# A change to a kernel

A Trainium2 kernel in Tile for eight cores. Each change is traced through the code before it is run; then its result is given, and at the end why.

## The inputs

From the reference program:

~~~python
kernel_name = 'mk_seq_preln_d1_jaxref_r2_58f5d5'
~~~

The reference program's inputs, by name, type and shape, before any split over the cores:

~~~text
L0_attn_hidden_states: bfloat16 [4, 1024, 1024]
L0_attn_Wq: bfloat16 [1024, 1024]
L0_attn_bq: bfloat16 [1024]
L0_attn_Wk: bfloat16 [1024, 1024]
L0_attn_bk: bfloat16 [1024]
L0_attn_Wv: bfloat16 [1024, 1024]
L0_attn_bv: bfloat16 [1024]
L0_ffn_weight: bfloat16 [1024, 1024]
L0_ffn_scale_weight: bfloat16 [1024]
L0_ffn_bias: bfloat16 [1024]
~~~

## The kernel

This version passes the check below.

~~~python
import concourse.bass as bass
from concourse import mybir
from concourse.masks import make_identity
from concourse.libnrt import (
    PhysicalAddress,
    get_dma_mask_from_physical,
    logical_to_physical_core_id,
)
F32 = mybir.dt.float32
BF = mybir.dt.bfloat16
ALU = mybir.AluOpType
ACT = mybir.ActivationFunctionType
AX = mybir.AxisListType
GROUP = [list(range(8))]
HEADS = ("core_b", "hbm")
def input_shard_spec():
    return {
        "L0_attn_hidden_states": ("core_a", HEADS, None),
        "L0_attn_Wq": (None, HEADS),
        "L0_attn_Wk": (None, HEADS),
        "L0_attn_Wv": (None, HEADS),
        "L0_attn_bq": (HEADS,),
        "L0_attn_bk": (HEADS,),
        "L0_ffn_weight": (HEADS, None),
        "L0_ffn_scale_weight": (HEADS,),
    }
def kernel(tc, ins, outs):
    nc = tc.nc
    x = ins["L0_attn_hidden_states"]
    out = outs[0]
    P = 128
    with (
        tc.sbuf_pool(name="const", bufs=1) as cp,
        tc.sbuf_pool(name="work", bufs=1) as wp,
        tc.sbuf_pool(name="stream", bufs=3) as sp,
        tc.psum_pool(name="psum", bufs=2) as pp,
        tc.tile_pool(name="dram", bufs=1, space=bass.MemoryType.DRAM) as dp,
    ):
        def ps(tag, shape, dt, bufs):
            return pp.tile(shape, dt, name=tag, tag=tag, bufs=bufs)
        ident = cp.tile([P, P], BF, name="ident")
        make_identity(nc, ident[:])
        strip = cp.tile([P, 64], BF, name="strip")
        nc.vector.memset(strip[:], 0.0)
        for s in range(2):
            nc.vector.memset(strip[64 * s : 64 * s + 64, 31 + s : 32 + s], 1.0)
        pfx = cp.tile([32, 32], BF, name="pfx")
        forced = cp.tile([32, 256], F32, name="forced")
        iota1 = cp.tile([P, 64], BF, name="iota1")
        mhalf = cp.tile([P, 8], F32, name="mhalf")
        nc.vector.memset(mhalf[:], -0.5)
        warm = cp.tile([P, 8], F32, name="warm")
        nc.scalar.activation(warm[:], mhalf[:], ACT.Exp)
        W = {}
        for k in "qkv":
            W[k] = cp.tile([P, 8, 256], BF, name="w" + k)
        def load_w(k, eng=nc.sync):
            eng.dma_start(out=W[k][:], in_=ins["L0_attn_W" + k].rearrange("(a p) c -> p a c", p=P))
        xo = [[cp.tile([P, 1024], BF, name=f"xo{p}{t}") for t in range(2)] for p in range(2)]
        for p in range(2):
            for t in range(2):
                nc.sync.dma_start(out=xo[p][t][:], in_=x[p, t * P : (t + 1) * P, :])
        load_w("q")
        brow = cp.tile([P, 2, 2], BF, name="brow")
        with nc.allow_non_contiguous_dma(reason="small bias columns"):
            nc.sync.dma_start(out=brow[:, 0, :], in_=ins["L0_attn_bq"].rearrange("(m p) -> p m", p=P))
            nc.sync.dma_start(out=brow[:, 1, :], in_=ins["L0_attn_bk"].rearrange("(m p) -> p m", p=P))
        bcol = cp.tile([P, 2, 2], F32, name="bcol")
        bvb = cp.tile([P, 1024], BF, name="bvb")
        fbb = cp.tile([P, 1024], BF, name="fbb")
        scl_b = cp.tile([P, 2], BF, name="scl_b")
        scl = cp.tile([P, 2], F32, name="scl")
        with nc.allow_non_contiguous_dma(reason="scale columns"):
            nc.sync.dma_start(out=scl_b[:], in_=ins["L0_ffn_scale_weight"].rearrange("(a p) -> p a", p=P))
        wn = sp.tile([P, 2, 1024], BF, name="wn", tag="t4", bufs=3)
        nc.sync.dma_start(out=wn[:], in_=ins["L0_ffn_weight"].rearrange("(t p) c -> p t c", p=P))
        def ln_stats(src):
            st = sp.tile([P, 2, 6], F32, name="st")
            for c in range(2):
                nc.vector.bn_stats(st[:, c, :], src[:, c * 512 : (c + 1) * 512])
            mv = sp.tile([P, 2], F32, name="mv")
            nc.vector.bn_aggr(mv[:], st[:])
            rs2 = sp.tile([P, 1], F32, name="rs2")
            nc.vector.tensor_scalar(mv[:, 1:2], mv[:, 1:2], 1e-5, None, op0=ALU.add)
            nc.gpsimd.tensor_tensor(rs2[:], mv[:, 1:2], mhalf[:, 0:1], op=ALU.pow)
            return mv, rs2
        def ln_apply(src, dst, st, eng=nc.vector):
            mv, rs2 = st
            eng.tensor_scalar(dst, src, mv[:, 0:1], rs2[:, 0:1], op0=ALU.subtract, op1=ALU.mult)
        def transpose8(src, dst3, eng):
            tp = ps("tp", [P, 8, P], BF, 2)
            for a in range(8):
                nc.tensor.transpose(tp[:, a, :], src[:, a * P : (a + 1) * P], ident[:])
            if eng == 2:
                nc.scalar.copy(dst3[:, 0:4], tp[:, 0:4])
                nc.vector.tensor_copy(dst3[:, 4:8], tp[:, 4:8])
            elif eng == 0:
                nc.vector.tensor_copy(dst3, tp[:])
            else:
                nc.scalar.copy(dst3, tp[:])
        QK = sp.tile([P, 8, 1024], BF, name="QK", tag="QK", bufs=1)
        KA1 = cp.tile([65, 4, 1024], BF, name="KA1")
        QAs = [[QK[0:65, 2 * m : 2 * m + 2, :] for m in range(2)],
               [W[k][0:65].rearrange("p a c -> p (a c)").rearrange("p (h q) -> p h q", h=2) for k in "qk"]]
        KAs = [QK[0:65, 4:8, :], KA1[:]]
        pts = [[cp.tile([P, 4, 2, P], BF, name=f"pt{t}{i}") for i in range(2)] for t in range(2)]
        VAs = [cp.tile([P, 8, 4, 65], BF, name=f"VA{i}") for i in range(2)]
        gblk = [cp.tile([P, P], BF, name=f"gblk{i}") for i in range(2)]
        def vkeys(j):
            return slice(j * P - 64, j * P + 64)
        def big(name):
            return sp.tile([P, 8, 1024], BF, name=name, tag="big", bufs=3)
        xnT = {}
        QT = [wp.tile([P, 2, 1024], BF, name=f"QT{i}") for i in range(2)]
        KT = [wp.tile([P, 2, 1024], BF, name=f"KT{i}") for i in range(2)]
        ul = {}
        q2s = [None, None]
        nmx = [wp.tile([P, 4, 8], BF, name=f"nmx{i}") for i in range(2)]
        def group(arm):
            root = arm.logical - arm.logical % 4
            return arm.logical % 4, [logical_to_physical_core_id(root + d) for d in range(4)]
        def ports(src, dst):
            return get_dma_mask_from_physical(src, dst)
        def spread(jobs, ns):
            for arm in tc.SwitchCoreId([mybir.EngineType.Pool], n=128):
                r, peers = group(arm)
                me = int(arm) % 128
                pas = [PhysicalAddress.from_phys(q) for q in peers]
                waits = []
                for sem, dst, pieces, acquire in jobs:
                    srcs = [pieces(d) for d in range(4)]
                    if srcs[0] is srcs[1]:
                        mask = ports(me, me)
                        for q in peers:
                            mask &= ports(me, q)
                        ts = [bass.RemoteDMATransfer(
                            dma_engine_mask=mask, src=srcs[0],
                            dsts=[bass.Dst(dst(r), rid=pa.rid, pnc=pa.pnc, write_sem=sem.sem) for pa in pas])]
                        inc = 4 * bin(mask).count("1")
                    else:
                        ts = []
                        inc = 0
                        for d in range(4):
                            ts.append(bass.RemoteDMATransfer(
                                dma_engine_mask=ports(me, peers[d]) & (0x1111 << d), src=srcs[d],
                                dst=bass.Dst(dst(r), rid=pas[d].rid, pnc=pas[d].pnc, write_sem=sem.sem)))
                            inc += bin(ports(peers[d], me) & (0x1111 << r)).count("1")
                    tcc.remote_dma_fused(ts)
                    waits.append((sem, inc, acquire))
                for sem, inc, acquire in waits:
                    tcc.wait_inc(sem, inc, acquire=acquire if isinstance(acquire, list) else [acquire],
                                 expected_ns=ns)
        def keep_warm(src, n):
            acc = ps("sc", [P, 512], F32, 2)
            for _ in range(n):
                nc.tensor.matmul(acc[:], ident[:], src, start=True, stop=True)
        xns = {}
        def own_stats(p, t):
            xns[p, t] = ln_stats(xo[p][t][:])
        def own_apply(p, t):
            xn = sp.tile([P, 1024], BF, name="xn", tag="xn", bufs=2)
            ln_apply(xo[p][t][:], xn[:], xns[p, t])
            xns[p, t] = xn
        def share_x(p):
            jobs = []
            for t in range(2):
                stg = sp.tile([P, 8, P], BF, name="stg", tag="stg", bufs=3)
                transpose8(xns[p, t][:], stg[:], 1 - t)
                jobs.append((xsem[2 * p + t], lambda r, t=t: xnT[p, t][:, r, :, :], lambda d, v=stg[:]: v, xnT[p, t][:]))
            spread(jobs, 7000)
        def scale_w():
            nc.scalar.copy(scl[:], scl_b[:])
            for t in range(2):
                nc.scalar.activation(wn[:, t, :], wn[:, t, :], ACT.Copy, scale=scl[:, t : t + 1])
        def share_w():
            jobs = []
            for t in range(2):
                stg = sp.tile([P, 8, P], BF, name="stg", tag="stg", bufs=3)
                transpose8(wn[:, t, :], stg[:], 1)
                jobs.append((wsem[t], lambda r, t=t: wTd[r // 2][:, 2 * (r % 2) + t, :, :], lambda d, v=stg[:]: v,
                             [wTd[0][:], wTd[1][:]]))
            spread(jobs, 8000)
        def proj(p, k, bi, dst):
            for o in range(4):
                t, m = (o % 2, o // 2) if k == "k" else (o // 2, o % 2)
                if True:
                    acc = ps("mm", [P, 512], F32, 2)
                    accv = acc[:].rearrange("p (r q) -> p r q", q=P)
                    for a in range(8):
                        nc.tensor.matmul(accv, W[k][:, a, m * P : (m + 1) * P], xnT[p, t][:, :, a, :],
                                         start=a == 0, stop=a == 7)
                        if k == "k" and p and a % 2 and a < 7:
                            yield
                    tv = dst[:, m, :].rearrange("p (r u q) -> p u r q", u=2, q=P)[:, t]
                    nc.scalar.activation(tv, accv, ACT.Identity, bias=bcol[:, bi, m : m + 1])
                    if k == "q":
                        qv = q2s[p][:, m, :].rearrange("p (r u q) -> p u r q", u=2, q=P)[:, t]
                        nc.scalar.activation(qv, accv, ACT.Square, bias=bcol[:, bi, m : m + 1])
                    yield
        def alloc_q2(p):
            q2s[p] = sp.tile([P, 2, 1024], BF, name="q2", tag="t4", bufs=3)
        def do_q(p):
            return proj(p, "q", 0, QT[p])
        def qa(p, m):
            for s in range(2):
                nc.sync.dma_start(out=QAs[p][m][0:64, s, :], in_=QT[p][64 * s : 64 * s + 64, m, :])
        def do_k(p):
            return proj(p, "k", 1, KT[p])
        def ka(p, m):
            for s in range(2):
                nc.sync.dma_start(out=KAs[p][0:64, 2 * m + s, :], in_=KT[p][64 * s : 64 * s + 64, m, :])
        def do_v(p):
            for j in range(8):
                acc = ps("mm", [P, 512], F32, 2)
                for a in range(8):
                    for s in range(2):
                        blk = (7 * s if j == 0 else j - 1 + s)
                        lo = 64 * s if j == 0 else 64 - 64 * s
                        nc.tensor.matmul(acc[64 * s : 64 * s + 64, 0:256], xnT[p, blk % 2][:, blk // 2, a, lo : lo + 64],
                                         W["v"][:, a, :], start=a == 0, stop=a == 7)
                nc.scalar.copy(VAs[p][:, j, :, 0:64], acc[:, 0:256].rearrange("p (h d) -> p h d", d=64))
                yield
        def pass1(p, ms=(0, 1)):
            for m in ms:
                for i in range(4):
                    accs = [ps("sc", [P, 512], F32, 2), ps("gs", [P, 512], F32, 2)]
                    for bb in range(2):
                        b = 2 * i + bb
                        for s in range(2):
                            q = QT[p][64 * s : 64 * s + 64, m, b * P : (b + 1) * P]
                            o = accs[s][:, bb * 256 : (bb + 1) * 256]
                            kk = KT[p][64 * s : 64 * s + 64, m, :]
                            if b == 0:
                                nc.tensor.matmul(o[:, 64:256], q, kk[:, 0:192], start=True, stop=True)
                                nc.tensor.matmul(o[:, 0:64], q, kk[:, 0:64], start=True, stop=True)
                            elif b == 7:
                                nc.tensor.matmul(o[:, 0:192], q, kk[:, 832:1024], start=True, stop=True)
                                nc.tensor.matmul(o[:, 192:256], q, kk[:, 960:1024], start=True, stop=True)
                            else:
                                nc.tensor.matmul(o, q, kk[:, b * P - 64 : b * P + 192], start=True, stop=True)
                    for s in range(2):
                        nc.vector.tensor_reduce(nmx[p][:, 2 * m + s, 2 * i : 2 * i + 2],
                                                accs[s][:].rearrange("p (b k) -> p b k", k=256),
                                                axis=AX.X, op=ALU.max, negate=True)
                    yield
                maxrow(p, m)
        def maxrow(p, m):
            tpm = ps("tp", [P, 8, P], BF, 2)
            nc.tensor.transpose(tpm[0:16, 0, :], nmx[p][:, 2 * m : 2 * m + 2, :].rearrange("p h b -> p (h b)"),
                                ident[:])
            nmT = sp.tile([16, P], BF, name="nmT", bufs=4)
            nc.vector.tensor_copy(nmT[:], tpm[0:16, 0, :])
            nmTs[p, m] = nmT
        nmTs = {}
        def put_max(p, m):
            nc.sync.dma_start(out=QAs[p][m][64:65, :, :].rearrange("o h (b q) -> o (h b) q", q=P),
                              in_=nmTs[p, m][:])
        def pass2(p, h, t):
            VA = VAs[p]
            QA, KA = QAs[p][h // 2], KAs[p]
            pt = pts[t][h % 2]
            for i in range(2):
                acc = ps("sc", [P, 512], F32, 2)
                for c in range(4):
                    b = 4 * i + 2 * (c // 2) + t
                    j = b + c % 2
                    o = acc[:, c * P : (c + 1) * P]
                    q = QA[:, h % 2, b * P : (b + 1) * P]
                    ks = min(max(j * P - 64, 0), 896)
                    nc.tensor.matmul(o, KA[:, h, ks : ks + P], q, start=True, stop=True)
                pv2 = pt[:].rearrange("p a k q -> p (a k q)")[:, i * 512 : (i + 1) * 512]
                if i == t:
                    e = slice(0, P) if t == 0 else slice(3 * P, 4 * P)
                    f = slice(P, 4 * P) if t == 0 else slice(0, 3 * P)
                    hp = slice(64 * t, 64 * t + 64)
                    nc.scalar.activation(pv2[hp, e], acc[hp, e], ACT.Exp, scale=0.125)
                    nc.scalar.activation(pv2[:, f], acc[:, f], ACT.Exp, scale=0.125)
                else:
                    nc.scalar.activation(pv2, acc[:], ACT.Exp, scale=0.125)
            yield
            pvb = ps("mm", [P, 512], F32, 2)
            pv = pvb[:, 0:260].rearrange("p (b d) -> p b d", d=65)
            for r in range(4):
                b = 2 * r + t
                for c in range(2):
                    j = (b + c) % 8
                    nc.tensor.matmul(pv[:, r, :], pt[:, r, c, :], VA[:, j, h, :], start=c == 0, stop=c == 1)
            if p not in ul:
                ul[p] = sp.tile([P, 8, 256], BF, name=f"ul{p}", tag="ul", bufs=1)
            rv = sp.tile([P, 4, 1], F32, name="rv")
            nc.vector.reciprocal(rv[:], pv[:, :, 64:65])
            nc.vector.tensor_tensor(rv[:], rv[:], byt(nmk[:, p, :, h], t), op=ALU.mult)
            nc.vector.tensor_tensor(byt(ul[p][:], t)[:, :, h * 64 : h * 64 + 64], pv[:, :, 0:64],
                                    rv[:].to_broadcast([P, 4, 64]), op=ALU.mult)
            yield
        def byt(v, t):
            return v.rearrange("p (r u) c -> p r u c", u=2)[:, :, t]
        def norms():
            n2 = wp.tile([32, 256], F32, name="n2")
            acc = ps("mm", [P, 512], F32, 2)
            k = 0
            for p in range(2):
                for m in range(2):
                    for c in range(4):
                        o = 8 * c + 4 * p + 2 * m
                        nc.tensor.matmul(acc[0:32, 0:256], strip[:, 31 - o : 63 - o],
                                         q2s[p][:, m, c * 256 : (c + 1) * 256], start=k == 0, stop=k == 15)
                        k += 1
            nc.scalar.copy(n2[:], acc[0:32, 0:256])
            return n2
        idf = cp.tile([64, 64], F32, name="idf")
        rkT = wp.tile([P, 2, 8, 4, 1], BF, name="rkT")
        nmk = wp.tile([P, 2, 8, 4, 1], F32, name="nmk")
        def topk(n2):
            nw = [wp.tile([32, 256], F32, name=f"nw{i}") for i in range(2)]
            def rounds(src, dst):
                for r in range(8):
                    nc.vector.max(dst[:, r * 8 : r * 8 + 8], src[:])
                    if r < 7:
                        nc.vector.match_replace(nw[r % 2][:], dst[:, r * 8 : r * 8 + 8], src[:], -1.0)
                        src = nw[r % 2]
                    yield
            c64 = wp.tile([32, 64], F32, name="c64")
            yield from rounds(n2, c64)
            tc1 = ps("gs", [P, 512], F32, 2)
            nc.tensor.transpose(tc1[0:64, 0:32], c64[:], idf[0:32, 0:32])
            cT = wp.tile([64, 4, 4, 8], F32, name="cT")
            nc.vector.tensor_copy(cT[:], tc1[0:64, 0:32].rearrange("k (c r) -> k c r", r=8).unsqueeze(2)
                                  .to_broadcast([64, 4, 4, 8]))
            tc2 = ps("gs", [P, 512], F32, 2)
            cand = tc2[0:32, 0:256]
            for c in range(4):
                nc.tensor.transpose(cand[:, 64 * c : 64 * c + 64],
                                    cT[:, c].rearrange("k q r -> k (q r)"), idf[:])
            yield
            m8 = wp.tile([32, 64], F32, name="m8")
            yield from rounds(cand, m8)
            mask = nw[0]
            nc.vector.scalar_tensor_tensor(mask[:], n2[:], m8[:, 61:62], forced[:], op0=ALU.is_ge, op1=ALU.max)
            rank = nw[1]
            nc.vector.tensor_tensor_scan(rank[:], mask[:], mask[:], 0.0, op0=ALU.add, op1=ALU.max)
            cnt = wp.tile([32, 1], BF, name="cnt")
            nc.vector.tensor_copy(cnt[:], rank[:, 255:256])
            acc = ps("gs", [P, 512], F32, 2)
            nc.tensor.matmul(acc[0:32, 0:1], pfx[:], cnt[:], start=True, stop=True)
            off = wp.tile([32, 1], F32, name="off")
            nc.vector.tensor_copy(off[:], acc[0:32, 0:1])
            nc.vector.scalar_tensor_tensor(rank[:], rank[:], off[:, 0:1], mask[:], op0=ALU.add, op1=ALU.mult)
            rk = wp.tile([32, 256], BF, name="rk")
            nc.vector.scalar_tensor_tensor(rk[:], rank[:], 64.0, rank[:], op0=ALU.is_le, op1=ALU.mult)
            tpr = ps("tp", [P, 8, P], BF, 2)
            for f in range(2):
                nc.tensor.transpose(tpr[:, f, 0:32], rk[:, f * P : (f + 1) * P], ident[0:32, 0:32])
            for p in range(2):
                nc.vector.tensor_copy(rkT[:, p, :, :, 0].rearrange("q (c f) h -> q f c h", f=2),
                                      tpr[:, 0:2, 0:32].rearrange("q f (c u h) -> q u f c h", u=2, h=4)[:, p])
            nc.vector.tensor_scalar(nmk[:], rkT[:], 0.0, None, op0=ALU.is_equal)
            yield
        Ss = {}
        def onehot(p, m, eng):
            hs = slice(2 * m, 2 * m + 2)
            if p not in Ss:
                Ss[p] = sp.tile([P, 8, 4, 64], BF, name=f"S{p}", tag="S", bufs=1)
            eng.tensor_tensor(Ss[p][:, :, hs], rkT[:, p, :, hs].to_broadcast([P, 8, 2, 64]),
                              iota1[:].unsqueeze(1).unsqueeze(1).to_broadcast([P, 8, 2, 64]), op=ALU.is_equal)
        STs = {}
        def qtok(p, m):
            tpq = ps("tp", [P, 8, P], BF, 2)
            for b in range(8):
                nc.tensor.transpose(tpq[:, b, :], QT[p][:, m, b * P : (b + 1) * P], ident[:])
            Qk = sp.tile([P, 8, P], BF, name="Qk", bufs=4)
            nc.scalar.copy(Qk[:], tpq[:])
            Qks[p, m] = Qk
            yield
        Qks = {}
        def late(i):
            if not lates:
                lates.append(sp.tile([P, 8, 1024], BF, name="late", tag="QK", bufs=1))
            return lates[0][:, i, :]
        lates = []
        def s_t(p, S, m):
            tps = ps("tp", [P, 8, P], BF, 2)
            for b in range(8):
                nc.tensor.transpose(tps[:, b, :], S[:, b, 2 * m : 2 * m + 2, :].rearrange("p h g -> p (h g)"),
                                    ident[:])
            if p:
                ST = late(6 + m).rearrange("p (a q) -> p a q", q=P)
            else:
                ST = sp.tile([P, 8, P], BF, name="ST", bufs=2)[:]
            nc.scalar.copy(ST, tps[:])
            return ST
        def global_a(p, m):
            S = Ss[p]
            Qk = Qks[p, m]
            qg = ps("mm", [P, 512], F32, 2)
            for b in range(8):
                nc.tensor.matmul(qg[:, 0:128], Qk[:, b, :],
                                 S[:, b, 2 * m : 2 * m + 2, :].rearrange("p h g -> p (h g)"),
                                 start=b == 0, stop=b == 7)
            QgT = sp.tile([P, 64], BF, name="QgT", bufs=2)
            for s in range(2):
                nc.vector.tensor_copy(QgT[64 * s : 64 * s + 64, :], qg[64 * s : 64 * s + 64, 64 * s : 64 * s + 64])
            yield
            ST = s_t(p, S, m)
            yield
            gm = sp.tile([P, 2], F32, name="gm", bufs=2)
            accs = []
            for n in range(2):
                acc = ps("gs", [P, 512], F32, 2)
                accs.append(acc)
                for s in range(2):
                    hp = slice(64 * s, 64 * s + 64)
                    nc.tensor.matmul(acc[hp, :], QgT[hp, :], KT[p][hp, m, n * 512 : (n + 1) * 512],
                                     start=True, stop=True)
                nc.vector.tensor_reduce(gm[:, n : n + 1], acc[:], axis=AX.X, op=ALU.max)
            gn = sp.tile([P, 1], F32, name="gn", bufs=2)
            nc.vector.tensor_scalar(gn[:], gm[:, 0:1], gm[:, 1:2], -0.125, op0=ALU.max, op1=ALU.mult)
            yield
            Pg = sp.tile([P, 1024], BF, name="Pg", bufs=2)
            gs = sp.tile([P, 2], F32, name="gs", bufs=2)
            for n in range(2):
                nc.scalar.activation(Pg[:, n * 512 : (n + 1) * 512], accs[n][:], ACT.Exp, bias=gn[:, 0:1],
                                     scale=0.125, accum_out=gs[:, n : n + 1])
            yield
            tpg = ps("tp", [P, 8, P], BF, 2)
            for j in range(8):
                if j == 0:
                    for s in range(2):
                        nc.tensor.transpose(tpg[64 * s : 64 * s + 64, 0, :], Pg[:, 960 * s : 960 * s + 64], ident[:])
                else:
                    nc.tensor.transpose(tpg[:, j, :], Pg[:, vkeys(j)], ident[:])
            PgT = sp.tile([P, 8, P], BF, name="PgT", bufs=2)
            nc.scalar.copy(PgT[:], tpg[:])
            gt = sp.tile([P, 1], F32, name="gt", bufs=2)
            nc.vector.tensor_tensor(gt[:], gs[:, 0:1], gs[:, 1:2], op=ALU.add)
            gr = sp.tile([P, 1], F32, name="gr", bufs=2)
            nc.vector.reciprocal(gr[:], gt[:])
            yield
            gc = ps("mm", [P, 512], F32, 2)
            for j in range(8):
                nc.tensor.matmul(gc[:, 0:128].rearrange("p (h d) -> p h d", d=64), PgT[:, j, :],
                                 VAs[p][:, j, 2 * m : 2 * m + 2, 0:64], start=j == 0, stop=j == 7)
            gb2 = gblk2[p][m]
            for s in range(2):
                hp = slice(64 * s, 64 * s + 64)
                nc.vector.tensor_scalar(gb2[hp, hp], gc[hp, hp], gr[hp, :], None, op0=ALU.mult)
            STs[p, m] = (ST, gb2)
            yield
        gblk2 = [gblk, [cp.tile([P, P], BF, name=f"gblkb{i}") for i in range(2)]]
        xbv = xo
        def addb():
            for p in range(2):
                for t in range(2):
                    nc.gpsimd.tensor_tensor(xbv[p][t][:], xo[p][t][:], bvb[:], op=ALU.add)
                    yield
        def combine(p, t):
            snd = sp.tile([P, 4, 256], BF, name="snd", tag="stg", bufs=3)
            for m in range(2):
                ST, gb2 = STs[p, m]
                sc = ps("mm", [P, 512], F32, 2)
                for r in range(4):
                    nc.tensor.matmul(sc[:, r * P : (r + 1) * P], ST[:, 2 * r + t, :], gb2[:], start=True, stop=True)
                nc.vector.tensor_tensor(snd[:, :, m * P : (m + 1) * P], sc[:].rearrange("p (b f) -> p b f", f=P),
                                        byt(ul[p][:], t)[:, :, m * P : (m + 1) * P], op=ALU.add)
                yield
            spread([(csem[2 * p + t], lambda r: rcv[p][t][:, r, :], lambda d: snd[:, d, :], rcv[p][t][:])], 4000)
        wT = []
        def prep_w():
            for i in range(2):
                wT.append(sp.tile([P, 4, 8, P], BF, name=f"wT{i}", tag="xnT", bufs=4))
                nc.sync.dma_start(out=wT[i][:], in_=wTd[i][:])
        def ffn_in(p, j):
            x1t = late(j)
            eng = nc.vector if p else nc.gpsimd
            eng.tensor_tensor(x1t, rcv[p][j][:].rearrange("p r f -> p (r f)"), xbv[p][j][:], op=ALU.add)
            yield
            st = ln_stats(x1t)
            yield
            xn2 = sp.tile([P, 1024], BF, name="xn2", tag="xn", bufs=2)
            if p:
                ln_apply(x1t, xn2[:], st)
            else:
                mv, rs2 = st
                nb = sp.tile([P, 1], F32, name="nb")
                nc.vector.tensor_scalar(nb[:], mv[:, 0:1], rs2[:, 0:1], -1.0, op0=ALU.mult, op1=ALU.mult)
                nc.scalar.activation(xn2[:], x1t, ACT.Identity, bias=nb[:, 0:1], scale=rs2[:, 0:1])
            ffst[p, j] = [xn2]
            yield
            x1b = sp.tile([P, 1024], F32, name="x1b", tag="t4", bufs=3)
            nc.gpsimd.tensor_tensor(x1b[:], x1t, fbb[:], op=ALU.add)
            ffst[p, j].append(x1b)
            yield
        ffst = {}
        obs = {}
        NEAR = (5, 6, 7)
        def ffn_tile(p, j):
            xn2 = ffst[p, j][0]
            x2T = late(2 + j).rearrange("p (a q) -> p a q", q=P)
            transpose8(xn2[:], x2T, 2 if p else 1 - j)
            yield
            ob = late(4 + j).rearrange("p (h c) -> p h c", c=512)
            obs[p, j] = ob
            for hf in range(2):
                acc = ps("mm" if (p, j, hf) == (0, 1, 0) else "gs", [P, 512], F32, 2)
                hs = slice(hf * 512, (hf + 1) * 512)
                for a in range(8):
                    nc.tensor.matmul(acc[:].rearrange("p (o q) -> p o q", q=P), x2T[:, a, :], wT[hf][:, :, a, :],
                                     start=a == 0, stop=a == 7)
                    if a % 2 and a < 7:
                        yield
                nc.vector.tensor_tensor(ob[:, hf, :], acc[:], ffst[p, j][1][:, hs], op=ALU.add)
                yield
        def send(p, j, hf, part=(1, 0)):
            hs = slice(hf * 512, (hf + 1) * 512)
            k = 4 * p + 2 * j + hf
            for arm in tc.SwitchCoreId([mybir.EngineType.Pool, mybir.EngineType.SP], n=128):
                r = arm.logical % 8
                root = arm.logical - r
                dst = logical_to_physical_core_id(root)
                if r and 1 in part:
                    pa = PhysicalAddress.from_phys(dst)
                    tcc.remote_dma(land[k][:, r - 1, :] if k in NEAR else land[k][r], obs[p, j][:, hf, :], remote_sem=osem[k], pid=pa.pnc,
                                   routing_id=pa.rid, dma_engine_mask=ports(int(arm) % 128, dst))
                elif not r and 0 in part:
                    inc = sum(bin(ports(logical_to_physical_core_id(root + o), dst)).count("1") for o in range(1, 8))
                    nc.sync.dma_start(out=out[p][j * P : (j + 1) * P, hs], in_=obs[p, j][:, hf, :])
                    tcc.wait_inc(osem[k], inc, acquire=[land[k][:]])
                    for g in range(2):
                        o = out[2 * g + p].rearrange("(r u q) c -> u r q c", r=4, u=2)[j]
                        lo = 1 - g
                        if k in NEAR:
                            nc.sync.dma_start(out=o[lo:, :, hs].rearrange("r q c -> q r c"),
                                              in_=land[k][:, 4 * g + lo - 1 : 4 * g + 3, :])
                        else:
                            nc.sync.dma_start(out=o[lo:, :, hs], in_=land[k][4 * g + lo : 4 * g + 4])
        def sends(p, j):
            for hf in range(2):
                send(p, j, hf)
        def run(*gens):
            gens = [iter(g) for g in gens]
            while gens:
                for g in list(gens):
                    if next(g, END) is END:
                        gens.remove(g)
        def chain(*gens):
            for g in gens:
                yield from g
        def call(f, *a):
            f(*a)
            yield
        def idle(n):
            for _ in range(n):
                yield
        END = object()
        def step(order):
            for o in order:
                if isinstance(o, tuple):
                    send(*o)
                else:
                    next(o, END)
        def late_loads():
            nc.sync.dma_start(out=bvb[:], in_=ins["L0_attn_bv"][:].partition_broadcast(P))
            nc.sync.dma_start(out=fbb[:], in_=ins["L0_ffn_bias"][:].partition_broadcast(P))
        wTd = [dp.tile([P, 4, 8, P], BF, name=f"wTd{i}") for i in range(2)]
        rcv = [[wp.tile([P, 4, 256], BF, name=f"rcv{p}{m}") for m in range(2)] for p in range(2)]
        land = [wp.tile([P, 7, 512], BF, name=f"land{k}") if k in NEAR else dp.tile([8, P, 512], BF, name=f"land{k}")
                for k in range(8)]
        for p in range(2):
            for t in range(2):
                xnT[p, t] = sp.tile([P, 4, 8, P], BF, name=f"xnT{p}{t}", tag="xnT", bufs=4)
        def setup():
            nc.vector.tensor_copy(idf[:], ident[0:64, 0:64])
            nc.vector.memset(pfx[:], 0.0)
            for c in (8, 16, 24):
                nc.vector.tensor_tensor(pfx[:, c:32], pfx[:, c:32], ident[0:32, 0 : 32 - c], op=ALU.add)
            nc.vector.memset(forced[:], 0.0)
            nc.vector.memset(forced[:, 255:256], 1.0)
            nc.vector.memset(forced[0:24, 255:256], 0.0)
            nc.vector.memset(forced[0:8, 0:1], 1.0)
            nc.gpsimd.iota(iota1[:], pattern=[[1, 64]], base=1, channel_multiplier=0,
                           allow_small_or_imprecise_dtypes=True)
            nc.vector.tensor_copy(bcol[:], brow[:])
            for p in range(2):
                nc.gpsimd.memset(KAs[p][64:65, :, :], 1.0)
            for i in range(2):
                nc.gpsimd.memset(pts[0][i][64:128, 0, 0, :], 0.0)
                nc.gpsimd.memset(pts[1][i][0:64, 3, 1, :], 0.0)
            for t in VAs:
                nc.gpsimd.memset(t[:, :, :, 64:65], 1.0)
            for t in gblk:
                nc.gpsimd.memset(t[:], 0.0)
            for t in gblk2[1]:
                nc.gpsimd.memset(t[:], 0.0)
        with (
            tc.manual_schedule(engines={mybir.EngineType.Pool, mybir.EngineType.SP}),
            tc.collective(replica_groups=GROUP, shared_outs=[t[:] for t in (*xnT.values(), *rcv[0], *rcv[1], *land, *wTd)], sems=18,
                          alternate_barrier_sems=True) as tcc,
        ):
            xsem, csem, osem = tcc.sems[0:4], tcc.sems[4:8], tcc.sems[8:16]
            wsem = tcc.sems[16:18]
            alloc_q2(0)
            alloc_q2(1)
            with tc.manual_schedule(engines={mybir.EngineType.DVE, mybir.EngineType.PE, mybir.EngineType.Activation}):
                own_stats(0, 0)
                own_stats(0, 1)
                own_apply(0, 0)
                own_apply(0, 1)
                share_x(0)
                keep_warm(xo[0][0][:, 0:512], 8)
                own_stats(1, 0)
                own_stats(1, 1)
                own_apply(1, 0)
                own_apply(1, 1)
                scale_w()
                share_x(1)
                setup()
                q0 = do_q(0)
                next(q0)
                load_w("k", nc.scalar)
                load_w("v", nc.scalar)
                run(q0)
                share_w()
                for m in range(2):
                    qa(0, m)
                run(do_q(1))
            late_loads()
            run(addb())
            n2 = norms()
            with tc.manual_schedule(engines={mybir.EngineType.DVE}):
                tk = topk(n2)
                for _ in range(9):
                    next(tk)
                k0, k1, v0 = do_k(0), do_k(1), do_v(0)
                next(k0)
                next(k0)
                next(tk)
                run(k0)
                for m in range(2):
                    ka(0, m)
                for _ in range(8):
                    next(tk)
                    next(v0)
                run(qtok(0, 0))
                run(v0)
                run(tk)
            with tc.manual_schedule(engines={mybir.EngineType.DVE, mybir.EngineType.PE, mybir.EngineType.Activation}):
                prep_w()
                pa, pb, kq = pass1(0, (0,)), pass1(0, (1,)), k1
                oh = {(p, m): call(onehot, p, m, nc.vector) for p in range(2) for m in range(2)}
                pm = {(p, m): call(put_max, p, m) for p in range(2) for m in range(2)}
                qt = {(p, m): qtok(p, m) for p in range(2) for m in range(2)}
                u = {(t, h): pass2(0, h, t) for t in range(2) for h in range(4)}
                a0, a1, a2, a3 = (u[0, h] for h in range(4))
                b0, b1, b2, b3 = (u[1, h] for h in range(4))
                g0, g1 = global_a(0, 0), global_a(0, 1)
                c0, c1 = combine(0, 0), combine(0, 1)
                def late_ka():
                    for m in range(2):
                        ka(1, m)
                        qa(1, m)
                v = do_v(1)
                step([pa, kq, kq, pa, kq, kq, qt[0, 1], pa, kq, kq, pa, kq, kq, pa, pm[0, 0], oh[0, 0], pb, kq, g0, g0, pb, kq,
                      g0, oh[0, 1], kq, kq, g0, a0, g1, g1, pb, kq, kq, g0, pb, kq, kq, g1, g1, v, pb, pm[0, 1], call(late_ka),
                      a1, g1, a0, g0, v, a2, a1, g1, a3, v, a2, a3, c0, c0, c0])
                pa, pb = pass1(1, (0,)), pass1(1, (1,))
                ffi = {(p, t): ffn_in(p, t) for p in range(2) for t in range(2)}
                fft = {(p, t): ffn_tile(p, t) for p in range(2) for t in range(2)}
                e, f, y, k = (fft[p, t] for p in range(2) for t in range(2))
                h0, h1, i0, i1 = (ffi[p, t] for p in range(2) for t in range(2))
                g0, g1 = global_a(1, 0), global_a(1, 1)
                step([oh[1, 0], h0, b0, qt[1, 0], pa, v, b1, g0, b0, pa, v, qt[1, 1], b1, pa, v, b2, pa, b2, pa, pm[1, 0], b3,
                      g0, g0, v, g0, h0, b3, c1, h0, c1, c1, oh[1, 1], h0, h1, v, g0, e, g1])
                a0, a1, a2, a3 = (pass2(1, h, 0) for h in range(4))
                b0, b1, b2, b3 = (pass2(1, h, 1) for h in range(4))
                d0, d1 = combine(1, 0), combine(1, 1)
                w = call(keep_warm, wT[0][:, 0, 0:4, :], 12)
                step([pb, e, e, g0, g1, pb, e, e, a0, (0, 0, 0, [1]), pb, e, e, a0, h1, pb, e, e, (0, 0, 1, [1]), h1, h1,
                      pb, pm[1, 1], (0, 0, 0, [0]), (0, 0, 1, [0]), g1, g1, a1, f, g1, a2, a1, f, f, g1, f, f, (0, 1, 0), a3, a2, a3, d0, d0, d0,
                      b0, f, b1, b0, f, b2, b1, f, b3, b2, f, (0, 1, 1), b3, d1, d1, d1,
                      i0, i0, i0, i0, w, y, y, y, i1, i1, y, y, (1, 0, 0), i1, i1, y, y, k, y, y, (1, 0, 1),
                      k, k, k, k, (1, 1, 0), k, k, k, k, (1, 1, 1), k])
~~~

## The check

Each version is built for the chip and then run in the instruction-level simulator with its race detector on. The run must end, and the outputs must be finite and agree with the reference within bounds. A version can fail by a data race, a semaphore race, a deadlock, NaN or inf, wrong values, a read of memory that it has not written, or a refusal by the build. The simulator fills memory that was never written with NaN and refuses most reads of bytes that still belong to an earlier tile. Tile gives a tile its slot at its first write; tiles of one tag take their slots in the order in which the code first writes them, while other ready work may be reordered; a deadlock over slots is found when the kernel is built.

## Change 1, to the kernel above

~~~diff
--- before.py
+++ after.py
@@ -668,14 +668,14 @@
                 e, f, y, k = (fft[p, t] for p in range(2) for t in range(2))
                 h0, h1, i0, i1 = (ffi[p, t] for p in range(2) for t in range(2))
                 g0, g1 = global_a(1, 0), global_a(1, 1)
-                step([oh[1, 0], h0, b0, qt[1, 0], pa, v, b1, g0, b0, pa, v, qt[1, 1], b1, pa, v, b2, pa, b2, pa, pm[1, 0], b3,
-                      g0, g0, v, g0, h0, b3, c1, h0, c1, c1, oh[1, 1], h0, h1, v, g0, e, g1])
+                step([oh[1, 0], h0, b0, qt[1, 0], pa, v, b1, g0, b0, pa, v, qt[1, 1], b1, pa, v, h0, b2, pa, g0, b2, g0, g0, h0,
+                      pa, pm[1, 0], oh[1, 1], b3, v, g1, pb, b3, c1, e, pb, c1, c1, h0, h1, e, e, v, g0])
                 a0, a1, a2, a3 = (pass2(1, h, 0) for h in range(4))
                 b0, b1, b2, b3 = (pass2(1, h, 1) for h in range(4))
                 d0, d1 = combine(1, 0), combine(1, 1)
                 w = call(keep_warm, wT[0][:, 0, 0:4, :], 12)
-                step([pb, e, e, g0, g1, pb, e, e, a0, (0, 0, 0, [1]), pb, e, e, a0, h1, pb, e, e, (0, 0, 1, [1]), h1, h1,
-                      pb, pm[1, 1], (0, 0, 0, [0]), (0, 0, 1, [0]), g1, g1, a1, f, g1, a2, a1, f, f, g1, f, f, (0, 1, 0), a3, a2, a3, d0, d0, d0,
+                step([pb, e, e, (0, 0, 0, [1]), a0, h1, g1, pb, e, e, h1, h1, a0, g0, e, e, (0, 0, 1, [1]), f, g1, pb, pm[1, 1],
+                      (0, 0, 0, [0]), (0, 0, 1, [0]), g1, a1, f, f, g1, a1, a2, f, f, (0, 1, 0), g1, a3, a2, a3, d0, d0, d0,
                       b0, f, b1, b0, f, b2, b1, f, b3, b2, f, (0, 1, 1), b3, d1, d1, d1,
                       i0, i0, i0, i0, w, y, y, y, i1, i1, y, y, (1, 0, 0), i1, i1, y, y, k, y, y, (1, 0, 1),
                       k, k, k, k, (1, 1, 0), k, k, k, k, (1, 1, 1), k])
~~~

### Trace

1. The diff, hunk by hunk.
- First `step` list: `h0` (second to fourth calls), `g0`, `oh[1, 1]`, `b2`, `b3`, `pa`, `e`, `pb` and `g1` move. Touched: tags "sc", "gs", "mm", "tp", the "QK" tag through `late(...)`, and DVE, PE and Activation order.
- Second `step` list: `pb`, `e`, `f`, `g0`, `g1`, `h1`, `a0`, `a1` and the sends `(0, 0, hf, ...)` move. Touched: `late(2..7)`, `obs`, `osem[0..1]`. Shapes and semaphore amounts are unaltered.

2. Call counts. `global_a` has six yields: `g0` now runs 4+1 times in the first list and once in the second; `g1` runs once, then five times. `pass1` needs five calls: `pa` gets 5, `pb` 2+3, and `pm[1, 0]` and `pm[1, 1]` follow the fifth. `ffn_in` needs four calls, and `h0` gets 4. `onehot` for `[1, 1]` precedes the first `g1`, which reads `Ss[1]`. No name is read before Python creates it.

3. The sends. `ffn_tile` yields once for the transpose, then four times per half. `e` runs three times in the first list, then twice; call 5 writes `ob[:, 0, :]`, and `(0, 0, 0, [1])` follows. Four more calls reach 9, then `(0, 0, 1, [1])` follows. `ffst[0, 0][1]` is appended by `h0` call 4, before `e` call 5. This closes.

4. Next, the tag "QK". `QK = sp.tile(..., tag="QK", bufs=1)` holds `QAs[0]` (`QK[0:65, 2 * m : 2 * m + 2, :]`) and `KAs[0]` (`QK[0:65, 4:8, :]`). `late` allocates its own tile under `tag="QK", bufs=1`. One slot means that the late tile's first write waits for the last access to `QK`. The readers are `pass2(0, h, t)`, in its first part: `nc.tensor.matmul(o, KA[:, h, ks : ks + P], q, ...)`. The last is the first call of `b3 = pass2(0, 3, 1)`.

5. First write of the late tile: `h0` call 1, `eng.tensor_tensor(x1t, ...)` on gpsimd. It precedes `b0` in both versions. Does that alone block? Pool stops there, but the scores of `b0` to `b3` use PE and Activation, with DVE reductions between them, and need no later Pool result. The wait on Pool alone can end.

6. Which instruction on another engine then waits for that Pool add? `h0` call 2 is `ln_stats(x1t)`, with `nc.vector.bn_stats(st[:, c, :], src[...])` on DVE. The old list has `... pm[1, 0], b3, g0, g0, v, g0, h0, b3 ...`, so call 2 came after the first `b3`, with every QK reader already ahead of it. The new list has `... pa, v, h0, b2, pa, g0, b2, g0, g0, h0, pa, pm[1, 0], oh[1, 1], b3 ...`. Now `bn_stats` stands before the first calls of both `b2` and `b3`. DVE, PE and Activation are all under `tc.manual_schedule`, so their order is the written one, and the Trainium skill's PSUM page describes VectorE's queue as strict FIFO.

7. Does the first call of `b3` need DVE work behind that `bn_stats`? The "sc" tag has two slots. After `h0` call 2, `b2` takes sc tiles A and B, read by Exp on Activation. The next `pa` is `pass1`'s fourth trip (i=3), which takes sc tile C and a gs tile; C is read by `nc.vector.tensor_reduce(nmx[p][...], accs[s]...)`, on DVE behind `bn_stats`. `b3` then takes D and E. D can use the slot of B, but E needs that of C, which only this reduction frees. The second half of the `b3` scores (i=1) therefore cannot be written, and it reads `QK`.

8. The circle: DVE `bn_stats` waits for the Pool add; the add waits for QK's slot; the slot waits for the `b3` score matmul into E; that waits for C's release; C waits for `tensor_reduce`, queued on DVE behind `bn_stats`. No step depends on timing.

9. A second circle is possible through Activation. `g0` call 2 runs `s_t(1, ...)`, where `ST = late(6 + m)...` and `nc.scalar.copy(ST, tps[:])`. It now precedes the Exps of `b3`, and also waits for QK's slot. A `b3` Exp queued on Activation behind this copy frees D. `b3`'s matmuls themselves need only A, B and C, so this copy alone need not close a circle. Step 8 does not rest on it.

10. Could the late write instead take the slot early, so that `b2` and `b3` read released bytes? The release of a tile depends on all its accessors, including those traced later; in the old order too the Pool add was written ahead of `b0`. So the add waits rather than overwriting.

11. Weighing: the sends and generator counts hold. The circle over the single "QK" slot is present on every schedule, since the three engine orders are fixed. It should be met when the build allocates slots, before any value is computed. Forecast: a deadlock, caused by `h0` call 2 standing ahead of the last readers of `QK`.

Verdict before the run: it deadlocks (chance of passing: 3 in 100).

### Result

The version deadlocked.

~~~text
concourse.bass_interp.DeadlockException: Deadlock detected!
Tile late_2969 (needed by I-2970, InstTensorTensor from kernel.py::475) is waiting for a slot of tag 'QK' of pool 'stream' (bufs=1); all of that tag's slots are held by QK_147.
Tile gs_3196 (needed by I-3197, InstMatmult from kernel.py::413) is waiting for a slot of tag 'gs' (without tag= or offset=, a tile's tag is its name) of pool 'psum' (bufs=2); all of that tag's slots are held by gs_3159, gs_3192.
If the tiles on a line above must be live at the same time, raise bufs= for their tag or give some of them another tag.
Core 0, ins I-3138, InstBNStats from kernel.py::80 deadlocked waiting for instruction I-2970, InstTensorTensor from kernel.py::475 to complete in instruction I-3138
Core 0, ins I-3139, InstBNStats from kernel.py::80 deadlocked waiting for instruction I-2970, InstTensorTensor from kernel.py::475 to complete in instruction I-3139
Core 0, ins I-3139, InstBNStats from kernel.py::80 deadlocked waiting for instruction I-3138, InstBNStats from kernel.py::80 to start in instruction I-3139
Core 0, ins I-3141, InstBNStatsAggregate from kernel.py::82 deadlocked waiting for instruction I-3138, InstBNStats from kernel.py::80 to complete in instruction I-3141
Core 0, ins I-3141, InstBNStatsAggregate from kernel.py::82 deadlocked waiting for instruction I-3139, InstBNStats from kernel.py::80 to complete in instruction I-3141
Core 0, ins I-3143, InstTensorScalarPtr from kernel.py::84 deadlocked waiting for instruction I-3141, InstBNStatsAggregate from kernel.py::82 to complete in instruction I-3143
Core 0, ins I-3144, InstTensorTensor from kernel.py::85 deadlocked waiting for instruction I-3141, InstBNStatsAggregate from kernel.py::82 to complete in instruction I-3144
Core 0, ins I-3144, InstTensorTensor from kernel.py::85 deadlocked waiting for instruction I-3143, InstTensorScalarPtr from kernel.py::84 to complete in instruction I-3144
[cut]
~~~

## Trying a fix

Step 8 found it: `late_2969`, first written by I-2970, waits for `QK_147`; I-3138 is the `bn_stats` waiting on I-2970. PE likely stops before `b3`, at `g0` call 3: `gs_3196` needs `gs_3159`, likely the fourth `pa`'s, whose reduction follows I-3138. `h0` calls 2 and 3 must follow `b3`'s scores.

~~~diff
--- before.py
+++ after.py
@@ -669,6 +669,6 @@
                 h0, h1, i0, i1 = (ffi[p, t] for p in range(2) for t in range(2))
                 g0, g1 = global_a(1, 0), global_a(1, 1)
-                step([oh[1, 0], h0, b0, qt[1, 0], pa, v, b1, g0, b0, pa, v, qt[1, 1], b1, pa, v, h0, b2, pa, g0, b2, g0, g0, h0,
-                      pa, pm[1, 0], oh[1, 1], b3, v, g1, pb, b3, c1, e, pb, c1, c1, h0, h1, e, e, v, g0])
+                step([oh[1, 0], h0, b0, qt[1, 0], pa, v, b1, g0, b0, pa, v, qt[1, 1], b1, pa, v, b2, pa, g0, b2, g0, g0,
+                      pa, pm[1, 0], oh[1, 1], b3, v, h0, g1, pb, h0, b3, c1, e, pb, c1, c1, h0, h1, e, e, v, g0])
                 a0, a1, a2, a3 = (pass2(1, h, 0) for h in range(4))
                 b0, b1, b2, b3 = (pass2(1, h, 1) for h in range(4))
~~~

DVE can now reduce the fourth `pa` and both gs tiles of `g0` before it meets `bn_stats`, so PE reaches both score tiles of `b3` and `QK` is released. The `ST` copy of `g0` still blocks Activation ahead of `b3`'s Exps, but the scores need only sc slots freed earlier, and `maxrow` has the second tp slot. `h0` keeps four calls, the third before `e`. The remaining risk is a miscounted slot or a second fault in the moved calls. Chance of passing: 85 in 100.

The patched version passed the check.

The run confirms that moving `h0` calls 2 and 3 behind `b3`'s first call cures the deadlock for the check; the patched version was not run on a chip. It gives up the early statistics. "must follow `b3`'s scores" is too strong: by the code, placing call 2 directly behind the fourth `pa` should also open the circle, as should a tile for `x1t` outside tag "QK".

## Why change 1 failed

The code fixes the rule: `QK` and the `late` tile share `tag="QK", bufs=1`, so the Pool add that opens `h0` waits for the last reader of `QK`, and nothing queued behind a wait on that add may be needed by that reader. In the passing kernel `b3`'s first call preceded `h0`'s second call, and `g0`'s second and third calls too.

On a chip. The build stops while the instructions are being ordered, so no program exists and nothing reaches a chip.

The trace in hindsight. The forecast was right, with the right root. Step 6 decided it: `h0`'s second call stands ahead of the last readers of `QK`.

Step 7's "which only this reduction frees" is false: a tile takes any free slot of its tag, so `b3`'s own Exp of D could free one for E. In the failing order that Exp stands behind step 9's copy, which also waits for QK's slot, so E would be stuck all the same. PE also stops earlier than steps 7 and 8 have it, at `g0`'s third call, on the second "gs" tile, and that circle needs no Activation copy. The trace never counted the "gs" tag: one tile from `pa`, two from `g0`, two slots.

The result settles step 10: `late` waits for `QK` and takes no bytes early. The patched version bears out step 9's reading that the copy alone closes no circle: it keeps `g0`'s second call ahead of `b3`'s first and passes. Recounted calls in steps 2 and 3 agree.

To carry over. When a manually ordered list is reshuffled around a tag with one slot, check that no in-order engine reaches a write or a read of the new tile before its own work that lets the old tile's last reader run, counting every PSUM tag on the way to that reader.
